# A change to a kernel

A Trainium2 kernel in Tile. Each change is traced through the code before it is run; then its result is given, and at the end why.

## The inputs

From the reference program:

~~~python
kernel_name = 'mk_seq_postln_d2_jaxref_r8_0ca6f2'
~~~

The reference program's inputs, by name, type and shape:

~~~text
L0_attn_x: float32 [8, 512, 128]
L0_attn_W_qkv: float32 [384, 128]
L0_attn_b_qkv: float32 [384]
L0_attn_W_out: float32 [128, 128]
L0_attn_b_out: float32 [128]
L0_ffn_w_gate: float32 [352, 128]
L0_ffn_w_up: float32 [352, 128]
L0_ffn_w_down: float32 [128, 352]
L1_attn_W_qkv: float32 [384, 128]
L1_attn_b_qkv: float32 [384]
L1_attn_W_proj: float32 [128, 128]
L1_attn_b_proj: float32 [128]
L1_ffn_wqkv: float32 [2, 128, 1536]
L1_ffn_q_scale: float32 [2, 64]
L1_ffn_k_scale: float32 [2, 64]
L1_ffn_wo: float32 [2, 512, 128]
L1_ffn_ln_g: float32 [2, 128]
L1_ffn_ln_b: float32 [2, 128]
L1_ffn_w1: float32 [2, 128, 682]
L1_ffn_b1: float32 [2, 682]
L1_ffn_w2: float32 [2, 341, 128]
L1_ffn_b2: float32 [2, 128]
~~~

## The kernel

This version passes the check below.

~~~python
from contextlib import ExitStack
import numpy as np
import concourse.bass as bass
import concourse.tile as tile
from concourse import mybir
from concourse._compat import with_exitstack
F32 = mybir.dt.float32
F32R = mybir.dt.float32r
BF16 = mybir.dt.bfloat16
I32 = mybir.dt.int32
AF = mybir.ActivationFunctionType
ALU = mybir.AluOpType
AX = mybir.AxisListType
PSUM = bass.MemoryType.PSUM
P = 128
B, S, D = 8, 512, 128
NT = S // P
G = 4
LN_EPS = 1e-5
C_ID, C_TRI, C_SEL, C_MASK0, C_MASK, C_ROT = 0, 128, 256, 512, 640, 768
C_ALL = C_ROT + 4 * NT * 64
W_Q, W_K, W_V, W_O, W_ALL = 0, 128, 256, 384, 512
NI = 352
F_ALL = 2 * 3 * P + NI
I_CH = [(0, 128), (128, 128), (256, 96)]
HID = 341
H_CH = [(0, 128), (128, 128), (256, 85)]
HEADS, DH, INNER = 8, 64, 512
@with_exitstack
def body(ctx, tc, x, consts, rows, wa0, wa1, acols, bo, wf, wqkv, wo, w1, w2, cols, b2r, qs, ks, out):
    nc = tc.nc
    outer = ctx.enter_context(tc.tile_pool(name="outer", bufs=1))
    xn = outer.tile([P, B * NT, D], F32, name="xn")
    xs = outer.tile([P, B * NT, D], F32, name="xs")
    cst = outer.tile([P, C_ROT], F32, name="cst")
    acol = outer.tile([P, 2, 4], F32, name="acol")
    rowq = outer.tile([16, S], F32R, name="rowq")
    rowk = outer.tile([17, S], F32R, name="rowk")
    sel = outer.tile([P, 2 * P], BF16, name="sel")
    tri = outer.tile([P, P], BF16, name="tri")
    wa = [outer.tile([P, W_ALL], F32, name=f"wa{i}") for i in range(2)]
    wqkv_s = outer.tile([P, 2, 3 * INNER], F32, name="wqkv_s")
    wo_s = outer.tile([P, 2, 4, D], F32, name="wo_s")
    w1_s = outer.tile([P, 2, 2 * HID], F32, name="w1_s")
    w2_s = outer.tile([P, 2, 3, D], F32, name="w2_s")
    cols_s = outer.tile([P, 2, 8], F32, name="cols_s")
    stats = outer.tile([P, B * NT, 2], F32, name="stats")
    xv = x.rearrange("b (c p) d -> p b c d", p=P)
    nc.sync.dma_start(out=cst[:, 0:C_MASK0], in_=consts[:, 0:C_MASK0])
    nc.sync.dma_start(out=xn[:, 0:NT, :], in_=xv[:, 0])
    nc.scalar.dma_start(out=wa[0], in_=wa0)
    nc.scalar.dma_start(out=acol, in_=acols)
    half = outer.tile([P, NT], F32, name="half")
    nc.vector.memset(half, -0.5)
    ident = cst[:, C_ID : C_ID + P]
    nc.vector.tensor_copy(sel, cst[:, C_SEL : C_SEL + 2 * P])
    nc.vector.tensor_copy(tri, cst[:, C_TRI : C_TRI + P])
    with tc.tile_pool(name="rw", bufs=1) as once:
        raw = once.tile([17, 2, S], F32, name="raw")
        nc.scalar.dma_start(out=raw, in_=rows)
        nc.vector.tensor_copy(rowq, raw[0:16, 0, :])
        nc.vector.tensor_copy(rowk, raw[:, 1, :])
    held = lambda **k: tc.keep_in_program_order(nc.sync.dma_start(**k))
    def load_late():
        for b in range(1, B):
            held(out=xn[:, b * NT : (b + 1) * NT, :], in_=xv[:, b])
        held(out=cst[:, C_MASK0:C_ROT], in_=consts[:, C_MASK0:C_ROT])
        held(out=wa[1], in_=wa1)
        held(out=wqkv_s, in_=wqkv.rearrange("l p f -> p l f"))
        held(out=wo_s, in_=wo.rearrange("l (c p) d -> p l c d", p=P))
        held(out=w1_s, in_=w1.rearrange("l p f -> p l f"))
        held(out=w2_s, in_=w2.rearrange("l (c p) d -> p l c d", p=P))
        held(out=cols_s, in_=cols)
    def add_and_stats(pool, ps, base, b, c0, n):
        i0 = b * NT + c0
        nc.vector.tensor_tensor(xs[:, i0 : i0 + n, :], ps, base[:, i0 : i0 + n, :], ALU.add)
        bn = pool.tile([P, n, 6], F32, tag="bn", name="bn", bufs=2)
        for c in range(n):
            nc.vector.bn_stats(bn[:, c, :], xs[:, i0 + c, :])
        for c in range(n):
            nc.vector.bn_aggr(stats[:, i0 + c, :], bn[:, c, :])
    def layernorm(pool, b, on_act=False):
        r = pool.tile([P, NT], F32, tag="rstd", name="rstd", bufs=2)
        nc.gpsimd.tensor_scalar_add(r, stats[:, b * NT : (b + 1) * NT, 1], LN_EPS)
        nc.gpsimd.tensor_tensor(r, r, half, ALU.pow)
        if on_act:
            m = pool.tile([P, NT], F32, tag="mr", name="mr", bufs=2)
            nc.gpsimd.tensor_tensor(m, stats[:, b * NT : (b + 1) * NT, 0], r, ALU.mult)
            nc.gpsimd.tensor_scalar_mul(m, m, -1.0)
            for c in range(NT):
                i = b * NT + c
                nc.scalar.activation(xn[:, i, :], xs[:, i, :], AF.Identity, bias=m[:, c : c + 1], scale=r[:, c : c + 1])
            return
        for c in range(NT):
            i = b * NT + c
            nc.gpsimd.tensor_scalar(
                xn[:, i, :], xs[:, i, :], stats[:, i, 0:1], r[:, c : c + 1], ALU.subtract, ALU.mult
            )
    def attention(li, alibi, qs_, ks_, late=None):
        w, col = wa[li], acol[:, li]
        mm = lambda *a, **k: tc.keep_in_program_order(nc.tensor.matmul(*a, **k))
        tr = lambda *a, **k: tc.keep_in_program_order(nc.tensor.transpose(*a, **k))
        with ExitStack() as st:
            pool = lambda name, bufs, **k: st.enter_context(tc.tile_pool(name=f"{name}{li}", bufs=bufs, **k))
            const, work = pool("ac", 1), pool("aw", 2)
            dram = pool("ad", 2, space=bass.MemoryType.DRAM)
            p_s, p_t, p_av = pool("as", 3, space=PSUM), pool("at", 4, space=PSUM), pool("aav", 1, space=PSUM)
            bank = lambda name: p_t.tile([P, S], F32, tag="t", name=name)
            bvb = const.tile([P, P], F32, name="bvb")
            nc.vector.tensor_copy(bvb, col[:, 3:4].broadcast_to([P, P]))
            crow = const.tile([P, P], F32, name="crow")
            nc.scalar.dma_start(out=crow, in_=bo[li].partition_broadcast(P))
            qb = const.tile([P, 1], F32, name="qb")
            nc.vector.tensor_tensor(qb, col[:, 0:1], col[:, 1:2], ALU.mult)
            va = []
            for i in range(2):
                v = const.tile([P, NT, 16, 32], F32, name=f"va{i}")
                nc.gpsimd.memset(v, 0.0)
                nc.gpsimd.memset(v[:, :, :, 8:9], 1.0)
                va.append(v)
            def begin_x(b, h):
                ps = bank("xt_ps")
                for c in range(NT):
                    tr(ps[:, c * P : (c + 1) * P], xn[:, b * NT + c, :], ident)
                h["xT"] = work.tile([P, S], F32, tag="xT", name="xT", bufs=1)
                nc.vector.tensor_copy(h["xT"], ps)
            def begin_qk(b, h, n):
                ps = bank("qk_ps")
                mm(ps, lhsT=w[:, n * P : (n + 1) * P], rhs=h["xT"], start=True, stop=True)
                t = work.tile([P, S], F32, tag=f"x{n}", name="x", bufs=1)
                if n == 0:
                    nc.scalar.activation(t, ps, AF.Identity, bias=qb, scale=col[:, 0:1])
                else:
                    nc.scalar.activation(t, ps, AF.Identity, bias=col[:, 2:3])
                parts = work.tile([P, 2, S], F32R, tag=f"hl{n}", name="parts", bufs=1)
                hi, lo = parts[:, 0, :], parts[:, 1, :]
                nc.gpsimd.tensor_copy(hi, t)
                nc.gpsimd.tensor_tensor(lo, t, hi.bitcast(F32), ALU.subtract)
                far = dram.tile([2, 2, 64, S], F32R, tag=f"far{n}", name="far")
                for j in range(2):
                    nc.sync.dma_start(
                        out=far[j].bitcast(F32).rearrange("a c t -> c a t"), in_=parts[64 * j : 64 * j + 64].bitcast(F32)
                    )
                h["far", n] = far
            def load_qk(b, h, n, part):
                dst, pp = (qs_, ks_)[n][b % 2], slice(4 * part, 4 * part + 4)
                for j in range(2):
                    both = h["far", n][j].bitcast(F32).rearrange("a (p d) t -> a d p t", d=8)
                    for r in range(4):
                        at = 64 * j + 8 * r
                        nc.sync.dma_start(
                            out=dst[at : at + 8, pp].bitcast(F32), in_=both[r // 2 if n == 0 else r % 2][:, pp]
                        )
            def begin_v(b, h):
                h["o"] = work.tile([P, NT, P], F32, tag="o", name="o", bufs=3)
                ps = bank("v_ps").rearrange("p (c d) -> p c d", c=NT)
                for c in range(NT):
                    mm(ps[:, c, :], lhsT=h["xT"][:, c * P : (c + 1) * P], rhs=w[:, W_V : W_V + P], start=True, stop=True)
                nc.scalar.copy(va[b % 2][:, :, :, 0:8], ps.rearrange("p c (h d) -> p c h d", d=8))
            def with_bias(b):
                for c in range(NT):
                    nc.gpsimd.tensor_tensor(xs[:, b * NT + c, :], xn[:, b * NT + c, :], crow, ALU.add)
            def corrected(ps, lo, at, stop):
                for a in range(2):
                    for j in range(2):
                        r = slice(64 * j, 64 * j + 64)
                        mm(
                            ps[j][:, lo + 64 * a : lo + 64 * a + 64], lhsT=sel[r, a * P : (a + 1) * P],
                            rhs=tri[r, at : at + 64], start=False, stop=stop and a == 1, skip_group_check=True,
                        )
            def step(u, i, v, k):
                if u:
                    blk, pp = i // 2, i % 2
                    p, lo = 2 * u["g"] + pp, (i // 2) * P
                    q, kk = qs_[u["b"] % 2], ks_[u["b"] % 2]
                    ps = [p_s.tile([P, S], F32, tag="s", name="s_ps") for j in range(2)]
                    for j in range(2):
                        r = slice(64 * j, 64 * j + 63)
                        mm(
                            ps[j], lhsT=q[r, p, lo : lo + P], rhs=kk[r, p, :], start=True, stop=not alibi,
                            skip_group_check=True,
                        )
                if v:
                    vp, vlo = 2 * v["g"] + k % 2, (k // 2) * P
                    q, kk = qs_[v["b"] % 2], ks_[v["b"] % 2]
                    ts = [bank("t_ps") for j in range(2)]
                    for j in range(2):
                        r = slice(64 * j, 64 * j + 64)
                        mm(
                            ts[j], lhsT=kk[r, vp, vlo : vlo + P], rhs=q[r, vp, :], start=True, stop=not alibi,
                            skip_group_check=True,
                        )
                if u:
                    if alibi:
                        corrected(ps, lo, 0, True)
                    if i == 0:
                        u["m"] = work.tile([P, 2, 2, NT], F32, tag="m", name="m")
                    for j in range(2):
                        nc.vector.tensor_reduce(u["m"][:, j, pp, blk : blk + 1], ps[j], AX.X, ALU.max)
                if v:
                    if alibi:
                        corrected(ts, vlo, 64, True)
                    for j in range(2):
                        e = work.tile([P, S], F32, tag="e", name="e", bufs=13)
                        nc.scalar.activation(e, ts[j], AF.Exp, scale=float(SLOPES[2 * vp + j]) if alibi else 1.0)
                        v["e"].append(e)
            def shift(u):
                ps = bank("m_ps")[0:16, 0:P]
                tr(ps, u["m"].rearrange("p j a c -> p (j a c)"), ident)
                mt = work.tile([16, P], F32R, tag="mt", name="mt")
                nc.scalar.copy(mt, ps)
                q, g = qs_[u["b"] % 2], u["g"]
                for j in range(2):
                    at = 64 * j + 63
                    nc.gpsimd.dma_start(
                        out=q[at : at + 1, 2 * g : 2 * g + 2, :].bitcast(F32).rearrange("o a (c t) -> o (a c) t", t=P),
                        in_=mt[8 * j : 8 * j + 8, :].bitcast(F32),
                    )
            def values(u, blk):
                if blk == 0:
                    u["av"] = p_av.tile([P, S], F32, tag="av", name="av")
                for r in range(4):
                    mm(
                        u["av"][32 * r : 32 * r + 32, :], lhsT=va[u["b"] % 2][:, blk, 4 * u["g"] + r, :],
                        rhs=u["e"][4 * blk + r], start=(blk == 0), stop=(blk == NT - 1),
                    )
                if blk == NT - 1:
                    u["avs"] = work.tile([P, S], F32, tag="avs", name="avs")
                    nc.scalar.copy(u["avs"], u["av"])
            def divide(u):
                ps = bank("o_ps").rearrange("p (n r c) -> p n r c", n=NT, r=4)
                for c in range(NT):
                    tr(ps[:, c, :, :].rearrange("p r c -> p (r c)"), u["avs"][:, c * P : (c + 1) * P], ident)
                den = work.tile([P, NT, 4], F32, tag="den", name="den")
                nc.vector.reciprocal(den, ps[:, :, :, 8])
                g = u["g"]
                nc.vector.tensor_tensor(
                    u["h"]["o"][:, :, g * 32 : (g + 1) * 32].rearrange("p c (r d) -> p c r d", d=8),
                    ps[:, :, :, 0:8],
                    den.unsqueeze(3).broadcast_to([P, NT, 4, 8]),
                    ALU.mult,
                )
                u["e"] = u["av"] = u["avs"] = None
            def end_o(h):
                ps = bank("ot_ps")
                for c in range(NT):
                    tr(ps[:, c * P : (c + 1) * P], h["o"][:, c, :], ident)
                h["oT"] = work.tile([P, S], F32, tag="oT", name="oT", bufs=1)
                nc.vector.tensor_copy(h["oT"], ps)
            def end_y(b, h):
                ps = bank("y_ps").rearrange("p (c d) -> p c d", c=NT)
                for c in range(NT):
                    mm(
                        ps[:, c, :], lhsT=h["oT"][:, c * P : (c + 1) * P], rhs=w[:, W_O : W_O + P], start=True, stop=True
                    )
                add_and_stats(work, ps, xs, b, 0, NT)
                layernorm(work, b)
            LAG, NU = 16, 2 * NT
            todo = {}
            later = lambda s, f, *a: todo.setdefault(s, []).append((f, a))
            batch, units = [{} for _ in range(B)], []
            for n in range(B * G):
                b, g = divmod(n, G)
                units.append({"b": b, "g": g, "h": batch[b], "e": []})
                s, z = n * NU, n * NU + LAG
                later(s + 9, shift, units[n])
                later(z + 12, divide, units[n])
                for blk in range(NT):
                    later(z + 2 * blk + 4, values, units[n], blk)
                if g == 0 and b + 1 < B:
                    early = max(s - 10, 1)
                    later(early, begin_x, b + 1, batch[b + 1])
                    later(early + 2, begin_qk, b + 1, batch[b + 1], 0)
                    later(early + 4, begin_qk, b + 1, batch[b + 1], 1)
                    for part in range(2):
                        for j in range(2):
                            later(s + 6 + 12 * part + 2 * j, load_qk, b + 1, batch[b + 1], j, part)
                    later(s + 20, begin_v, b + 1, batch[b + 1])
                    later(s + 20, with_bias, b + 1)
                if g == G - 1:
                    later(z + 15, end_o, batch[b])
                    later(z + 18, end_y, b, batch[b])
            begin_x(0, batch[0])
            begin_qk(0, batch[0], 0)
            begin_qk(0, batch[0], 1)
            for part in range(2):
                for j in range(2):
                    load_qk(0, batch[0], j, part)
            begin_v(0, batch[0])
            ps = bank("c_ps")[:, 0:P]
            mm(ps, lhsT=bvb, rhs=w[:, W_O : W_O + P], start=True, stop=True)
            nc.vector.tensor_tensor(crow, ps, crow, ALU.add)
            with_bias(0)
            if late:
                late()
            for s in range(B * G * NU + LAG + 20):
                n, i = divmod(s, NU)
                m, k = divmod(s - LAG, NU)
                step(units[n] if n < B * G else None, i, units[m] if 0 <= m < B * G else None, k)
                for f, a in todo.pop(s, []):
                    f(*a)
            assert not todo
    def ffn0():
        with ExitStack() as st:
            pool = lambda name, bufs, **k: st.enter_context(tc.tile_pool(name=f"f{name}", bufs=bufs, **k))
            const, work = pool("c", 1), pool("w", 2)
            p_g, p_t = pool("g", 2, space=PSUM), pool("t", 4, space=PSUM)
            def quantized(src, n, tag):
                nb = n // 16
                blocks = lambda t: t.rearrange("p (n k) -> p n k", k=16)
                over = lambda t: t.unsqueeze(2).broadcast_to([P, nb, 16])
                tile_ = lambda name, w: work.tile([P, w], F32, tag=f"{name}{tag}", name=name)
                sc, inv, y, m = tile_("sc", nb), tile_("inv", nb), tile_("y", n), tile_("m", n)
                nc.vector.tensor_reduce(sc, blocks(src), AX.X, ALU.max, apply_absolute_value=True)
                nc.vector.tensor_scalar(sc, sc, float(np.float32(1.0) / np.float32(6.0)), 1e-12, ALU.mult, ALU.max)
                nc.vector.reciprocal(inv, sc)
                nc.vector.tensor_scalar_mul(inv, inv, 1.0 - 2.0**-23)
                nc.gpsimd.tensor_tensor(blocks(y), blocks(src), over(inv), ALU.mult)
                nc.vector.tensor_single_scalar(m.bitcast(I32), y.bitcast(I32), 0x7F800000, ALU.bitwise_and)
                nc.vector.tensor_scalar(m, m, 1.0, 1.5 * 2.0**22, ALU.max, ALU.mult)
                nc.vector.tensor_tensor(y, y, m, ALU.add)
                nc.vector.tensor_tensor(y, y, m, ALU.subtract)
                nc.gpsimd.tensor_tensor(blocks(y), blocks(y), over(sc), ALU.mult)
                return y
            wgu = const.tile([P, 2, NI], F32, name="wgu")
            wd = const.tile([P, 3, D], F32, name="wd")
            wraw = const.tile([P, F_ALL], F32, name="wraw")
            nc.sync.dma_start(out=wraw, in_=wf)
            for j in range(2):
                wq = quantized(wraw[:, j * 3 * P : (j + 1) * 3 * P], 3 * P, "w")
                ps = p_t.tile([P, 3 * P], F32, tag="tr", name="w_ps")
                for c in range(3):
                    nc.tensor.transpose(ps[:, c * P : (c + 1) * P], wq[:, c * P : (c + 1) * P], ident)
                nc.scalar.copy(wgu[:, j, :], ps[:, 0:NI])
            wq = quantized(wraw[:, 6 * P : F_ALL], NI, "w")
            ps = p_t.tile([P, 3, P], F32, tag="tr", name="wd_ps")
            for c, (at, n) in enumerate(I_CH):
                nc.tensor.transpose(ps[0:n, c, :], wq[:, at : at + n], ident)
            for c, (at, n) in enumerate(I_CH):
                nc.scalar.copy(wd[0:n, c, :], ps[0:n, c, :])
            def begin(b):
                return quantized(xn[:, b * NT : (b + 1) * NT, :].rearrange("p c d -> p (c d)"), S, "x")
            def gated(b, xq):
                ps = p_t.tile([P, S], F32, tag="tr", name="xq_ps")
                for c in range(NT):
                    nc.tensor.transpose(ps[:, c * P : (c + 1) * P], xq[:, c * P : (c + 1) * P], ident)
                xqT = work.tile([P, S], F32, tag="xqT", name="xqT")
                nc.scalar.copy(xqT, ps)
                hq = []
                for half in range(2):
                    h = work.tile([P, 2, NI], F32, tag="h", name="h")
                    for t in range(2):
                        c = 2 * half + t
                        gp = p_g.tile([P, NI], F32, tag="g", name="gp")
                        up = p_g.tile([P, NI], F32, tag="u", name="up")
                        for j, ps in enumerate((gp, up)):
                            nc.tensor.matmul(
                                ps, lhsT=xqT[:, c * P : (c + 1) * P], rhs=wgu[:, j, :], start=True, stop=True
                            )
                        si = work.tile([P, NI], F32, tag="si", name="si")
                        nc.scalar.activation(si, gp, AF.Silu)
                        nc.vector.tensor_tensor(h[:, t, :], up, si, ALU.mult)
                    hq.append(quantized(h.rearrange("p t i -> p (t i)"), 2 * NI, "h"))
                return hq
            def down(b, hq):
                for half in range(2):
                    hT = work.tile([P, 3, 2, P], F32, tag="hT", name="hT")
                    for c, (at, n) in enumerate(I_CH):
                        ps = p_t.tile([P, 2, P], F32, tag="tr", name="hq_ps")
                        for t in range(2):
                            nc.tensor.transpose(ps[0:n, t, :], hq[half][:, t * NI + at : t * NI + at + n], ident)
                        nc.scalar.copy(hT[0:n, c], ps[0:n])
                    yp = p_t.tile([P, 2, D], F32, tag="tr", name="yp")
                    for t in range(2):
                        for c, (at, n) in enumerate(I_CH):
                            nc.tensor.matmul(
                                yp[:, t, :], lhsT=hT[0:n, c, t, :], rhs=wd[0:n, c, :], start=(c == 0), stop=(c == 2)
                            )
                    add_and_stats(work, yp, xn, b, 2 * half, 2)
                layernorm(work, b, on_act=True)
            xq = begin(0)
            before = None
            for b in range(B):
                hq = gated(b, xq)
                if b + 1 < B:
                    xq = begin(b + 1)
                if before:
                    down(*before)
                before = (b, hq)
            down(*before)
    def ffn1():
        mm = lambda *a, **k: tc.keep_in_program_order(nc.tensor.matmul(*a, **k))
        tr = lambda *a, **k: tc.keep_in_program_order(nc.tensor.transpose(*a, **k))
        act = lambda *a, **k: tc.keep_in_program_order(nc.scalar.activation(*a, **k))
        copy = lambda *a: tc.keep_in_program_order(nc.scalar.copy(*a))
        with ExitStack() as st:
            pool = lambda name, bufs, **k: st.enter_context(tc.tile_pool(name=f"l{name}", bufs=bufs, **k))
            const = pool("c", 1)
            p_qk, p_s, p_b = pool("q", 1, space=PSUM), pool("s", 1, space=PSUM), pool("b", 4, space=PSUM)
            bank = lambda name: p_b.tile([P, S], F32, tag="b", name=name)
            tiles = lambda t: t.rearrange("p (c d) -> p c d", c=NT)
            heads = lambda t: t.rearrange("p (h d) -> p h d", h=HEADS)
            PAD, K = 64, 2 * B
            tab = const.tile([P, 2, 2, 2, NT, DH], F32, name="tab")
            identb = const.tile([P, P], BF16, name="identb")
            nc.vector.tensor_copy(identb, ident)
            mask = const.tile([P, 2, 4, P], BF16, name="mask")
            for i, at in enumerate((C_MASK0, C_MASK)):
                nc.vector.tensor_copy(mask[:, i], cst[:, at : at + P].unsqueeze(1).broadcast_to([P, 4, P]))
            b2 = const.tile([P, 2, D], F32, name="b2")
            for l in range(2):
                nc.sync.dma_start(out=b2[:, l, :], in_=b2r[l].partition_broadcast(P))
            kTs = []
            for i in range(2):
                t = const.tile([P, 4, PAD + S], F32, name=f"kT{i}")
                nc.gpsimd.memset(t[:, :, 0:PAD], 0.0)
                kTs.append(t)
            with tc.tile_pool(name="lr", bufs=1) as once:
                rot = once.tile([P, 4, NT, DH], F32, name="rot")
                nc.sync.dma_start(out=rot.rearrange("p a c d -> p (a c d)"), in_=consts[:, C_ROT:C_ALL])
                sc = once.tile([P, 2, 2, DH], F32, name="sc")
                for l in range(2):
                    nc.sync.dma_start(out=sc[:, l, 0, :], in_=qs[l].partition_broadcast(P))
                    nc.sync.dma_start(out=sc[:, l, 1, :], in_=ks[l].partition_broadcast(P))
                for l in range(2):
                    for n in range(2):
                        s = lambda a, z: sc[:, l, n, a:z].unsqueeze(1).broadcast_to([P, NT, z - a])
                        for k, a, z, by in ((0, 0, 64, (0, 64)), (1, 0, 32, (32, 64)), (1, 32, 64, (0, 32))):
                            nc.gpsimd.tensor_tensor(
                                tab[:, l, n, k, :, a:z], rot[:, 2 * n + k, :, a:z], s(*by), ALU.mult
                            )
            ps = bank("b1_ps")
            for l in range(2):
                for j in range(2):
                    for c, (at, n) in enumerate(H_CH):
                        i = 6 * l + 3 * j + c
                        w = w1_s[:, l, j * HID + at : j * HID + at + n]
                        mm(ps[0:n, i : i + 1], lhsT=w, rhs=cols_s[:, l, 7:8], start=True, stop=True)
                        nc.vector.tensor_tensor(
                            cols_s[0:n, l, 3 * j + c : 3 * j + c + 1], ps[0:n, i : i + 1],
                            cols_s[0:n, l, 3 * j + c : 3 * j + c + 1], ALU.add,
                        )
            for l in range(2):
                nc.gpsimd.tensor_scalar_mul(w1_s[:, l, :], w1_s[:, l, :], cols_s[:, l, 6:7])
            work = pool("w", 2)
            item = [{} for _ in range(K)]
            chunk = [{} for _ in range(NT * K)]
            def shifted(src, name):
                h = work.tile([P, NT, D], F32, tag=name, name=name, bufs=1)
                nc.gpsimd.memset(h[0:1, 0, 64:128], 0.0)
                for at, n in ((0, 112), (112, 15)):
                    nc.sync.dma_start(out=h[at + 1 : at + 1 + n, :, 64:128], in_=src[at : at + n, :, 64:128])
                nc.sync.dma_start(out=h[0:1, 1:NT, 64:128], in_=src[P - 1 : P, 0 : NT - 1, 64:128])
                nc.sync.dma_start(out=h[:, :, 0:64], in_=src[:, :, 0:64])
                return h
            def transposed(src, name, bufs):
                ps = bank(name)
                for c in range(NT):
                    tr(ps[:, c * P : (c + 1) * P], src[:, c, :], ident)
                t = work.tile([P, S], F32, tag=name, name=name, bufs=bufs)
                copy(t, ps)
                return t
            def rows_of(k):
                return slice((k % B) * NT, (k % B + 1) * NT)
            def proj(k, c, h):
                l = k // B
                if c == 0:
                    item[k]["ss"] = work.tile([P, NT, 2 * HEADS], F32, tag="ss", name="ss")
                ps = p_qk.tile([P, 2, INNER], F32, tag="qk", name="qk_ps")
                for n in range(2):
                    mm(
                        ps[:, n, :], lhsT=item[k]["hT"][:, c * P : (c + 1) * P],
                        rhs=wqkv_s[:, l, n * INNER : (n + 1) * INNER], start=True, stop=True,
                    )
                sq = work.tile([P, 2 * INNER], F32, tag="sq", name="sq", bufs=1)
                act(sq, ps.rearrange("p n f -> p (n f)"), AF.Square)
                r = work.tile([P, 2, INNER], F32, tag="r", name="r", bufs=6)
                t2 = work.tile([P, 2, INNER], F32, tag="t2", name="t2")
                for n in range(2):
                    cos, sin = (tab[:, l, n, i, c, :] for i in range(2))
                    nc.vector.tensor_tensor(
                        heads(r[:, n]), heads(ps[:, n]), cos.unsqueeze(1).broadcast_to([P, HEADS, DH]), ALU.mult
                    )
                    for a in (0, 32):
                        nc.vector.tensor_tensor(
                            heads(t2[:, n])[:, :, a : a + 32], heads(ps[:, n])[:, :, 32 - a : 64 - a],
                            sin[:, a : a + 32].unsqueeze(1).broadcast_to([P, HEADS, 32]), ALU.mult,
                        )
                nc.vector.tensor_reduce(
                    item[k]["ss"][:, c, :], sq.rearrange("p (h d) -> p h d", d=DH), AX.X, ALU.add
                )
                nc.gpsimd.tensor_tensor(r, r, t2, ALU.add)
                h["r"] = r
                if c == NT - 1:
                    inverse_root(k)
            def inverse_root(k):
                ss = item[k]["ss"].rearrange("p c h -> p (c h)")
                y, t = (work.tile([P, NT * 2 * HEADS], F32, tag=n, name=n) for n in ("nrm", "nt"))
                nc.vector.tensor_scalar_max(ss, ss, 1e-24)
                nc.vector.tensor_single_scalar(y.bitcast(I32), ss.bitcast(I32), 1, ALU.logical_shift_right)
                nc.vector.tensor_single_scalar(y.bitcast(I32), y.bitcast(I32), 0x7FFFFFFF, ALU.bitwise_xor)
                nc.vector.tensor_scalar_mul(y, y, 1.8352575e-20)
                for i in range(3):
                    nc.vector.scalar_tensor_tensor(t, ss, -0.5, y, ALU.mult, ALU.mult)
                    nc.vector.tensor_tensor(t, t, y, ALU.mult)
                    nc.vector.scalar_tensor_tensor(y, t, 1.5, y, ALU.add, ALU.mult)
                item[k]["nrm"] = y.rearrange("p (c n h) -> p c n h", c=NT, n=2)
            def k_norm(k, c, h):
                r = h["r"]
                nc.gpsimd.tensor_tensor(
                    heads(r[:, 1]), heads(r[:, 1]), item[k]["nrm"][:, c, 1, :].unsqueeze(2).broadcast_to([P, HEADS, DH]),
                    ALU.mult,
                )
            def operands(k, c, h):
                r = h.pop("r")
                h["qT"] = work.tile([P, 4, P], F32, tag="qT", name="qT")
                for n, dst in ((0, h["qT"]), (1, kTs[k % 2][:, :, PAD + c * P : PAD + (c + 1) * P])):
                    ps = tiles(bank("t_ps"))
                    for i in range(4):
                        tr(ps[:, i, :], r[:, n, i * P : (i + 1) * P], ident)
                    copy(dst, ps)
            def scores(k, c, h):
                kT, qT = kTs[k % 2], h.pop("qT")
                sp = [p_s.tile([P, 4, P], F32, tag=f"s{s}", name="sp") for s in range(2)]
                for s in range(2):
                    mm(sp[s], lhsT=identb, rhs=mask[:, min(c, 1)], start=True, stop=False, skip_group_check=True)
                for pr in range(4):
                    for s in range(2):
                        r = slice(64 * s, 64 * s + 64)
                        for w in range(2):
                            at = c * P + 64 * w
                            mm(
                                sp[s][64 * w : 64 * w + 64, pr, :], lhsT=qT[r, pr, 64 * w : 64 * w + 64],
                                rhs=kT[r, pr, at : at + P], start=False, stop=pr == 3 and w == 1, skip_group_check=True,
                            )
                m = work.tile([P, 2, 4], F32, tag="m", name="m")
                for s in range(2):
                    nc.vector.tensor_reduce(m[:, s, :], sp[s], AX.X, ALU.max)
                nq = item[k]["nrm"][:, c, 0, :].rearrange("p (r s) -> p s r", s=2)
                nc.vector.scalar_tensor_tensor(m, m, -1.0, nq, ALU.mult, ALU.mult)
                v_of(k, c, h)
                pw = work.tile([P, 2, 4, P], F32, tag="pw", name="pw", bufs=3)
                den = work.tile([P, 2, 4], F32, tag="den", name="den")
                for s in range(2):
                    for pr in range(4):
                        act(
                            pw[:, s, pr, :], sp[s][:, pr, :], AF.Exp, bias=m[:, s, pr : pr + 1],
                            scale=nq[:, s, pr : pr + 1], accum_out=den[:, s, pr : pr + 1],
                        )
                nc.vector.reciprocal(den, den)
                nc.gpsimd.tensor_tensor(
                    pw.rearrange("p s r k -> p (s r) k"), pw.rearrange("p s r k -> p (s r) k"),
                    den.rearrange("p s r -> p (s r)").unsqueeze(2).broadcast_to([P, HEADS, P]), ALU.mult,
                )
                h["pw"] = pw
            def v_of(k, c, h):
                ps = bank("v_ps")
                mm(
                    ps, lhsT=item[k]["hT"][:, c * P : (c + 1) * P],
                    rhs=wqkv_s[:, k // B, 2 * INNER : 3 * INNER], start=True, stop=True,
                )
                v = work.tile([P, INNER], F32, tag="v", name="v", bufs=4)
                even = work.tile([P, INNER], F32, tag="ve", name="ve", bufs=4)
                copy(v, ps)
                if c == 0:
                    nc.gpsimd.memset(even[0:64], 0.0)
                else:
                    nc.sync.dma_start(out=even[0:64], in_=item[k]["v"][64:128])
                nc.sync.dma_start(out=even[64:128], in_=v[0:64])
                item[k]["v"] = v
                h["v"] = (even, v)
            def weights_T(k, c, h):
                pw = h.pop("pw")
                h["pT"] = work.tile([P, 2, 4, P], F32, tag="pT", name="pT")
                for s in range(2):
                    ps = tiles(bank("p_ps"))
                    for pr in range(4):
                        tr(ps[:, pr, :], pw[:, s, pr, :], ident)
                    nc.vector.tensor_copy(h["pT"][:, s], ps)
            def values(k, c, h):
                v, pT = h.pop("v"), h.pop("pT")
                ps = tiles(bank("o_ps"))
                for pr in range(4):
                    for w in range(2):
                        for s in range(2):
                            n = 2 * pr + s
                            mm(
                                ps[64 * s : 64 * s + 64, pr, 64 * w : 64 * w + 64],
                                lhsT=v[w][:, n * DH : (n + 1) * DH], rhs=pT[:, s, pr, 64 * w : 64 * w + 64],
                                start=True, stop=True,
                            )
                h["oT"] = work.tile([P, 4, P], F32, tag="oT", name="oT")
                nc.vector.tensor_copy(h["oT"], ps)
            def sums(j, z):
                ps, adds = bank("y_ps"), []
                if 0 <= j < LAST:
                    (k, c), oT = divmod(j, NT), chunk[j].pop("oT")
                    for i in range(4):
                        mm(ps[:, 0:D], lhsT=oT[:, i, :], rhs=wo_s[:, k // B, i, :], start=(i == 0), stop=(i == 3))
                    adds.append((ps[:, 0:D], (k % B) * NT + c, xs if k >= B else xn))
                if 0 <= z < LAST:
                    (k, c), u = divmod(z, NT), item[z // NT]["u"]
                    for i, (at, n) in enumerate(H_CH):
                        mm(
                            ps[:, D : 2 * D], lhsT=u[0:n, i, c * P : (c + 1) * P], rhs=w2_s[0:n, k // B, i, :],
                            start=(i == 0), stop=(i == 2),
                        )
                    adds.append((ps[:, D : 2 * D], (k % B) * NT + c, xs))
                for y, i, to in adds:
                    nc.vector.tensor_tensor(xs[:, i, :], y, to[:, i, :], ALU.add)
                if z >= B * NT and z % NT == NT - 1:
                    finished(z // NT - B)
            def normed(k):
                l, h = k // B, shifted(xs[:, rows_of(k), :], "hn")
                x = xs[:, rows_of(k), :]
                st_ = work.tile([P, NT, 2], F32, tag="st", name="st")
                bn = work.tile([P, NT, 6], F32, tag="bnh", name="bnh")
                for c in range(NT):
                    nc.vector.bn_stats(bn[:, c, :], h[:, c, :])
                for c in range(NT):
                    nc.vector.bn_aggr(st_[:, c, :], bn[:, c, :])
                r = work.tile([P, NT], F32, tag="rh", name="rh")
                nc.gpsimd.tensor_scalar_add(r, st_[:, :, 1], LN_EPS)
                nc.gpsimd.tensor_tensor(r, r, half, ALU.pow)
                for c in range(NT):
                    nc.gpsimd.tensor_scalar(
                        h[:, c, :], h[:, c, :], st_[:, c, 0:1], r[:, c : c + 1], ALU.subtract, ALU.mult
                    )
                nc.gpsimd.tensor_tensor(x, x, b2[:, l, :].unsqueeze(1).broadcast_to([P, NT, D]), ALU.add)
                if l:
                    nc.gpsimd.tensor_tensor(x, x, xn[:, rows_of(k), :], ALU.add)
                item[k]["hn"] = h
            def normed_T(k):
                item[k]["nT"] = transposed(item[k].pop("hn"), "nT", 1)
            def geglu(k):
                l, nT = k // B, item[k]["nT"]
                u = work.tile([P, 3, S], F32, tag="u", name="u", bufs=1)
                for c, (at, n) in enumerate(H_CH):
                    gp, ap = bank("gp"), bank("ap")
                    for ps, o in ((gp, HID), (ap, 0)):
                        mm(ps[0:n], lhsT=w1_s[:, l, o + at : o + at + n], rhs=nT, start=True, stop=True)
                    act(u[0:n, c, :], gp[0:n], AF.Gelu, bias=cols_s[0:n, l, 3 + c : 4 + c])
                    nc.vector.scalar_tensor_tensor(
                        u[0:n, c, :], ap[0:n], cols_s[0:n, l, c : c + 1], u[0:n, c, :], ALU.add, ALU.mult
                    )
                item[k]["u"] = u
            def finished(b):
                bn = work.tile([P, NT, 6], F32, tag="bnf", name="bnf")
                for c in range(NT):
                    nc.vector.bn_stats(bn[:, c, :], xs[:, b * NT + c, :])
                for c in range(NT):
                    nc.vector.bn_aggr(stats[:, b * NT + c, :], bn[:, c, :])
                layernorm(work, b)
                nc.sync.dma_start(out=ov[:, b], in_=xn[:, b * NT : (b + 1) * NT, :])
            ov = out.rearrange("b (c p) d -> p b c d", p=P)
            def load(k):
                item[k]["h"] = shifted((xs if k >= B else xn)[:, rows_of(k), :], "hq")
            def load_T(k):
                item[k]["hT"] = transposed(item[k].pop("h"), "hT", 3)
            LAST = NT * K
            def at_(j, f):
                if 0 <= j < LAST:
                    f(*divmod(j, NT), chunk[j])
            load(0)
            load_T(0)
            for t in range(LAST + 15):
                k, c = divmod(t, NT)
                if c == 1 and k + 1 < K:
                    load(k + 1)
                at_(t - 5, operands)
                at_(t - 4, k_norm)
                at_(t - 7, weights_T)
                at_(t, proj)
                if c == 1 and 0 <= k - 3 < K:
                    normed_T(k - 3)
                at_(t - 5, scores)
                sums(t - 8, t - 15)
                at_(t - 7, values)
                if c == 3:
                    if k + 1 < K:
                        load_T(k + 1)
                    if 0 <= k - 2 < K:
                        normed(k - 2)
                if c == 2 and 0 <= k - 3 < K:
                    geglu(k - 3)
    with tc.tile_pool(name="ops", bufs=1) as ops:
        qs_, ks_ = ([ops.tile([P, 8, S], F32R, name=f"{n}{i}") for i in range(2)] for n in "qk")
        for i in range(2):
            nc.vector.memset(qs_[i].bitcast(F32), 0.0)
            nc.gpsimd.memset(ks_[i].bitcast(F32), 0.0)
        def constant_rows(i, start):
            for j in range(2):
                for t, at, src in ((ks_[i], 63, rowk[16:17]), (qs_[i], 32, rowq), (ks_[i], 32, rowk[0:16])):
                    n = src.shape[0]
                    start(
                        out=t[64 * j + at : 64 * j + at + n].bitcast(F32),
                        in_=src.bitcast(F32).unsqueeze(1).broadcast_to([n, 8, S]),
                    )
        def first_late():
            constant_rows(1, held)
            load_late()
        constant_rows(0, nc.sync.dma_start)
        attention(0, True, qs_, ks_, first_late)
        for i in range(2):
            for j in range(2):
                nc.gpsimd.memset(ks_[i][64 * j + 32 : 64 * j + 48].bitcast(F32), 0.0)
        ffn0()
        attention(1, False, qs_, ks_)
    ffn1()
SLOPES = np.power(np.float32(2.0), np.float32(8.0) * np.arange(0, -16, -1, dtype=np.float32) / np.float32(16)).astype(
    np.float32
)
def _constants():
    p, f = np.arange(P)[:, None], np.arange(P)[None, :]
    c = np.zeros((P, C_ALL), np.float32)
    c[:, C_ID : C_ID + P] = p == f
    i = p % 64
    c[:, C_TRI : C_TRI + 64] = -2.0 * np.maximum(f[:, 0:64] - i, 0)
    c[:, C_TRI + 64 : C_TRI + P] = -2.0 * np.maximum(i - f[:, 0:64], 0)
    for a in range(2):
        c[:, C_SEL + a * P : C_SEL + (a + 1) * P] = f == 64 * a + i
    seen = (f >= i) & (f <= i + 64)
    c[:, C_MASK : C_MASK + P] = np.where(seen, 0.0, -1e30)
    c[:, C_MASK0 : C_MASK0 + P] = np.where(seen & ((p >= 64) | (f >= 64)), 0.0, -1e30)
    half = np.arange(0, DH, 2, dtype=np.float32)
    inv_freq = np.float32(1.0) / np.float32(10000.0) ** (half / np.float32(DH))
    t = np.arange(S, dtype=np.float32)
    freqs = (t[:, None] * inv_freq[None, :]).astype(np.float64)
    base = (half + np.float32(0.4 * DH)) / np.float32(1.4 * DH)
    power = (t - S // 2) / np.float32(32.0)
    scale = base.astype(np.float64)[None, :] ** power.astype(np.float64)[:, None]
    cos, sin = np.cos(freqs), np.sin(freqs)
    for n, sc in enumerate((8.0 * scale, 1.0 / scale)):
        for k, (a, z) in enumerate(((cos, cos), (-sin, sin))):
            tab = np.concatenate([a * sc, z * sc], 1).reshape(NT, P, DH).transpose(1, 0, 2)
            at = C_ROT + (2 * n + k) * NT * DH
            c[:, at : at + NT * DH] = tab.reshape(P, NT * DH)
    at, blk = np.arange(S) - S // 2, np.arange(S) // 64
    rows = np.zeros((17, 2, S), np.float32)
    for n in range(8):
        sign = np.where(blk <= n, 1.0, -1.0)
        rows[n, 0], rows[8 + n, 0] = blk == n, (blk == n) * at
        rows[n, 1], rows[8 + n, 1] = sign * at, -sign
    rows[16, 1] = -1.0
    return c, rows
def _attention_layout(w_qkv, b_qkv, w_out):
    order = np.arange(P).reshape(8, 2, 8).transpose(1, 0, 2).reshape(-1)
    w = np.zeros((P, W_ALL), np.float32)
    w[:, W_Q : W_Q + P] = w_qkv[0:P][order].T
    w[:, W_K : W_K + P] = w_qkv[P : 2 * P][order].T
    w[:, W_V : W_V + P] = w_qkv[2 * P :].T
    w[:, W_O : W_O + P] = w_out.T
    c = np.zeros((P, 4), np.float32)
    c[:, 1], c[:, 2], c[:, 3] = b_qkv[0:P][order], b_qkv[P : 2 * P][order], b_qkv[2 * P :]
    return w, c, order // 8
def kernel(**inputs):
    import concourse.bacc as _bacc
    from concourse.bass_utils import run_bass_kernel_spmd as _run
    a = {k: np.ascontiguousarray(v) for k, v in inputs.items()}
    consts, dist = _constants()
    wa, acols = [], []
    for l, out_w in ((0, "L0_attn_W_out"), (1, "L1_attn_W_proj")):
        w, c, head = _attention_layout(a[f"L{l}_attn_W_qkv"], a[f"L{l}_attn_b_qkv"], a[out_w])
        c[:, 0] = 8.0**-0.5 / (SLOPES[head] if l == 0 else 1.0)
        wa.append(w)
        acols.append(c)
    wf = np.zeros((P, F_ALL), np.float32)
    for n, name in enumerate(("L0_ffn_w_gate", "L0_ffn_w_up")):
        for c, (at, rows) in enumerate(I_CH):
            wf[0:rows, (3 * n + c) * P : (3 * n + c + 1) * P] = a[name][at : at + rows]
    wf[:, 6 * P :] = a["L0_ffn_w_down"]
    w2 = np.zeros((2, 3 * P, D), np.float32)
    w2[:, 0:HID] = a["L1_ffn_w2"]
    cols = np.zeros((P, 2, 8), np.float32)
    for half in range(2):
        for c, (at, n) in enumerate(H_CH):
            cols[0:n, :, 3 * half + c] = a["L1_ffn_b1"][:, half * HID + at : half * HID + at + n].T
    for n, name in enumerate(("L1_ffn_ln_g", "L1_ffn_ln_b")):
        cols[:, :, 6 + n] = a[name].T
    given = {
        "x": a["L0_attn_x"], "consts": consts, "rows": dist, "wa0": wa[0], "wa1": wa[1],
        "acols": np.stack(acols, 1), "bo": np.stack([a["L0_attn_b_out"], a["L1_attn_b_proj"]]),
        "wf": wf, "wqkv": a["L1_ffn_wqkv"], "wo": a["L1_ffn_wo"], "w1": a["L1_ffn_w1"], "w2": w2,
        "cols": cols, "b2r": a["L1_ffn_b2"], "qs": a["L1_ffn_q_scale"], "ks": a["L1_ffn_k_scale"],
    }
    given = {f"in_{k}": np.ascontiguousarray(v) for k, v in given.items()}
    nc = _bacc.Bacc("TRN2", target_bir_lowering=False, num_devices=1)
    args = [nc.dram_tensor(k, v.shape, mybir.dt.from_np(v.dtype), kind="ExternalInput").ap() for k, v in given.items()]
    args.append(nc.dram_tensor("out", (B, S, D), F32, kind="ExternalOutput").ap())
    with tile.TileContext(nc) as tc:
        body(tc, *args)
    r = _run(nc, [given], core_ids=[0])
    return r.results[0]["out"]
~~~

## The check

Each version is built for the chip and then run in the instruction-level simulator with its race detector on. The run must end, and the outputs must be finite and agree with the reference within bounds. A version can fail by a data race, a semaphore race, a deadlock, NaN or inf, wrong values, a read of memory that it has not written, or a refusal by the build. The simulator fills memory that was never written with NaN and refuses most reads of bytes that still belong to an earlier tile. Tile gives a tile its slot at its first write; tiles of one tag take their slots in the order in which the code first writes them, while other ready work may be reordered; a deadlock over slots is found when the kernel is built.

## Change 1, to the kernel above

~~~diff
--- before.py
+++ after.py
@@ -673,16 +673,15 @@
                 at_(t, proj)
                 if c == 1 and 0 <= k - 3 < K:
                     normed_T(k - 3)
+                if c == 2 and 0 <= k - 3 < K:
+                    geglu(k - 3)
+                if c == 3 and k + 1 < K:
+                    load_T(k + 1)
                 at_(t - 5, scores)
                 sums(t - 8, t - 15)
                 at_(t - 7, values)
-                if c == 3:
-                    if k + 1 < K:
-                        load_T(k + 1)
-                    if 0 <= k - 2 < K:
-                        normed(k - 2)
-                if c == 2 and 0 <= k - 3 < K:
-                    geglu(k - 3)
+                if c == 3 and 0 <= k - 2 < K:
+                    normed(k - 2)
     with tc.tile_pool(name="ops", bufs=1) as ops:
         qs_, ks_ = ([ops.tile([P, 8, S], F32R, name=f"{n}{i}") for i in range(2)] for n in "qk")
         for i in range(2):
~~~

### Trace

1. The diff has one hunk, in the `for t in range(LAST + 15)` loop of `ffn1`.
   - `geglu(k - 3)`, at c == 2, moves from the end of the trip to before `scores`, `sums` and `values`. It touches tag "u" (bufs=1), two "b" PSUM banks per chunk (bufs=4), `nT`, `w1_s` and `cols_s`.
   - `load_T(k + 1)`, at c == 3, moves to the same place. It touches tag "hT" (bufs=3), tag "hq" and one "b" bank.
   - `normed(k - 2)` stays at the end of c == 3, with only its `if` rewritten.

2. `load_T`: is a third hT slot free earlier in the trip? `load_T(k + 1)` runs at t = 4k+3. `hT` of item k is read by `proj` at t = 4k..4k+3, and by `v_of` inside `scores` at t-5, thus at t = 4k+5..4k+8. At t = 4k+3, `scores` handles j = 4k-2, which belongs to item k-1. The live tiles are k-1, k and k+1, which makes three. The displaced one, k-2, had its last read at t = 4(k-2)+8 = 4k, in an earlier trip. With k = 5, t is 23, item 4 is live, and item 3 had its last read at t = 20. This closes on `transposed(item[k].pop("h"), "hT", 3)`.

3. `load_T`: is its source present? `load(k + 1)` runs at c == 1 of the same k, t = 4k+1, and stores `item[k]["h"]`. The pop at 4k+3 follows it. The next "hq" write is at 4k+5. Its single bank is evacuated by `copy(t, ps)`, whose only slot need is an hT slot. Closed.

4. `geglu`: are its inputs there? `normed_T(k - 3)` sets `item[k]["nT"]` at c == 1, one trip earlier, and the next `nT` is written at the next c == 1. The columns in `cols_s` were finished before the loop. Closed.

5. `geglu`: who still reads the previous u? For item m, `geglu(m)` runs at t = 4(m+3)+2 = 4m+14. The reader is `sums(t - 8, t - 15)`, with z = t-15 and `u = item[z // NT]["u"]`.
   - m = 0: geglu at t = 14, and reads z = 0, 1, 2, 3 at t = 15, 16, 17, 18.
   - m = 1: geglu at t = 18 (k = 4, c = 2).
   - In general, the last read of u(m) is at t = 4m+18, exactly the trip of `geglu(m + 1)`.
   
   Before the change, `sums` came first in that trip. Now `geglu(1)` is written before `sums(10, 3)`, whose `lhsT=u[0:n, i, c * P : (c + 1) * P]` with c = 3 still reads u(0).

6. Can the scheduler rescue this by letting the read go first? Tag "u" is declared `name="u", bufs=1`, so u(1) gets its slot at its first write, `act(u[0:n, c, :], gp[0:n], AF.Gelu, ...)`. That write needs u(0) released, which needs all of u(0)'s accessors, the z = 3 matmuls among them. Those are `mm`, wrapped by `tc.keep_in_program_order`, so on TensorE they stand behind every matmul of `geglu(1)` and of `scores` at t = 18.

7. Can the matmuls of `geglu(1)` all finish without that write? They take `gp, ap = bank("gp"), bank("ap")` for three entries of `H_CH`, which is six tiles of tag "b" over four banks. At best chunks 0 and 1 fill four banks. The fifth tile, chunk 2's gp, needs a bank freed, and chunk 0's gp is freed only after its Gelu, which waits for the u slot. Older b tiles cannot help, since four slots cannot hold six unreleased tiles. The ring is:
   - Gelu chunk 0 of item 1 waits for u(0)'s release.
   - The release waits for the z = 3 matmuls.
   - Those are kept behind the chunk 2 matmul of `geglu(1)`.
   - That matmul waits for a bank held until a Gelu of item 1.

8. A second ring exists on ScalarE. `act` and `copy` are kept in program order, so `copy(v, ps)` in `v_of` and the Exp calls of `scores(13)` stand behind the blocked Gelu. The `y_ps` bank of `sums` is also a later "b" tile, first written after `v_ps`. Bank supply therefore stops there as well.

9. Could it end as stale data or wrong values instead? The read through `item[0]["u"]` names the old tile, and its slot is not handed over before that read, so no overwrite takes place. The first `geglu(0)` at t = 14 finds a free slot. The ring first appears at t = 18 and would recur for every later item.

10. `normed(k - 2)`: its order against `sums` in the trip is unchanged, and "hn" is popped at the next trips' `normed_T`. Closed.

11. Weighing: the `load_T` move is sound, with three live hT tiles in three slots. The `geglu` move puts the write of a single-buffered u ahead of the last read of the previous u, with TensorE order pinned and only four banks for six tiles. The cycle holds on every schedule, so the forecast is a deadlock over slots, found while the kernel is built.

Verdict before the run: it deadlocks (chance of passing: 2 in 100).

### Result

The version deadlocked.

~~~text
DeadlockException: Deadlock detected!
Tile hq_16538 (needed by I-16539, InstMemset from kernel.py::450) is waiting for a slot of tag 'hq' (without tag= or offset=, a tile's tag is its name) of pool 'lw' (bufs=1); all of that tag's slots are held by hq_16003.
Tile hn_16934 (needed by I-16935, InstMemset from kernel.py::450) is waiting for a slot of tag 'hn' (without tag= or offset=, a tile's tag is its name) of pool 'lw' (bufs=1); all of that tag's slots are held by hn_16399.
Tile u_16172 (needed by I-16177, InstActivation from kernel.py::394) is waiting for a slot of tag 'u' (without tag= or offset=, a tile's tag is its name) of pool 'lw' (bufs=1); all of that tag's slots are held by u_15641.
Tile gp_16185 (needed by I-16187, InstMatmult from kernel.py::392) is waiting for a slot of tag 'b' of pool 'lb' (bufs=4); all of that tag's slots are held by ap_16174, ap_16180, gp_16173, gp_16179.
If the tiles on a line above must be live at the same time, raise bufs= for their tag or give some of them another tag.
  line 789, in kernel: with tile.TileContext(nc) as tc:
~~~

## Trying a fix

Steps 5 to 7 found it: `u_16172`, wanted by Activation I-16177, waits on `u_15641`, while `gp_16185` waits on the four held "b" banks. The hq and hn lines follow from that stall. The repair tried here lets two u tiles live together, keeping `geglu` early.

~~~diff
--- before.py
+++ after.py
@@ -635,5 +635,5 @@
             def geglu(k):
                 l, nT = k // B, item[k]["nT"]
-                u = work.tile([P, 3, S], F32, tag="u", name="u", bufs=1)
+                u = work.tile([P, 3, S], F32, tag="u", name="u", bufs=2)
                 for c, (at, n) in enumerate(H_CH):
                     gp, ap = bank("gp"), bank("ap")
~~~

`geglu(m + 1)` at t = 4m+18 takes the slot of u(m-1), last read at t = 4m+14, so its Gelu calls run and free the banks. The cost is 6144 bytes per partition. The tiles live in `ffn1` then total roughly 204 KiB, against about 208 KiB usable and roughly 203 KiB in `attention`, which already builds. hT, hq and hn keep enough slots. The narrow margin is the main risk. Chance of passing: 92 in 100.

The patched version passed the check.

The pass confirms that a second u slot breaks the ring and that its 6144 bytes per partition fit; the patched version was not run on a chip. The totals of 204 and 203 KiB remain estimates. The patch cures the fault for the check and keeps every move of the change, giving up only that SBUF space. Writing `sums(t - 8, t - 15)` before the early `geglu(k - 3)` is another place to mend, untested.

## Why change 1 failed

The deciding rule comes from Tile's slot handling and the code: with `bufs=1`, a tile's first write waits until the tag's slot is released by the last use of the earlier tile, and `tc.keep_in_program_order` forbids that use to pass the matmuls written before it. One of those matmuls, the chunk 2 gp of the new `geglu`, waits for a "b" bank, and all four banks are held until Gelu calls that write the new u; this closes the ring. Before the change, `sums` was written ahead of `geglu` in the c == 2 trip, so the last read of u never stood behind the next write.

On a chip. The build stops while the instructions are being ordered, so no program exists and nothing reaches a chip.

The trace in hindsight. Steps 5 to 7 decided it and hold. The result settles the question in step 9 of stale data against a slot wait: the build reported the wait on 'u'. The message also lists waits of 'hq' and 'hn', which the trace did not forecast; its closings in steps 3 and 10 concern order, and these waits are likely downstream. The pass of the patched version, which changes only the count of u slots, bears this out: no slot of 'hq', 'hn' or 'b' had to be added. The message does not say which item is first; item 1 at t = 18 follows from the code.

To carry over. When a producer of a `bufs=1` tile is moved earlier in a pipelined loop, compute the trip of the previous tile's last read; if that reader now stands after the new tile's first write, in the same trip or a later one, check whether everything pinned before the reader, the producer's own matmuls included, can finish without that write and with the banks available.
